# A change to a kernel

A Trainium2 kernel in raw Bass. Each change is traced through the code before it is run; then its result is given, and at the end why.

## The inputs

The reference program's inputs, by name, type and shape:

~~~text
x: float32 [8, 128, 256]
ctx_2048: float32 [8, 128, 256]
mask_SxS2_bc0: bool [128, 128]
mask_BxS2_bk0: bool [8, 128]
g_xattn: float32 [1]
g_ffn: float32 [1]
L0_xattn_Wq: float32 [256, 256]
L0_xattn_bq: float32 [256]
L0_xattn_Wk: float32 [64, 256]
L0_xattn_bk: float32 [64]
L0_xattn_Wv: float32 [64, 256]
L0_xattn_bv: float32 [64]
L0_xattn_Wo: float32 [256, 256]
L0_xattn_bo: float32 [256]
L0_ffn_router_w: float32 [256, 16]
L0_ffn_gate_w: float32 [16, 256, 96]
L0_ffn_up_w: float32 [16, 256, 96]
L0_ffn_down_w: float32 [16, 96, 256]
~~~

## The kernel

This version passes the check below. Parts that the changes do not touch are left out, as marked.

~~~python
import numpy as np
from contextlib import ExitStack
import concourse.bass as bass
from concourse import mybir
P = 128
NB = 8
L = 128
NT = NB * L
D = 256
DC = D // P
HD = 8
G = 8
R = 4
GH = G // 2
QR = GH * HD
NQ = 2
TH = NT // NQ
TPH = NB // NQ
E = 16
F = 96
EPS = 1e-5
BIG = float(2 ** 100)
SCALE = 1.0 / float(np.sqrt(np.float32(HD)))
VW = 32
KR = 3 * QR + 2 * G
KZ = 3
LEAD = 12
CH = NB * G
FT = E * F // P
WR = 2
GUC = 2 * DC * P
C_ID, C_G, C_IOTA, C_EPS, C_MH, C_ONE, C_N = 0, 128, 144, 160, 168, 176, 180
F32 = mybir.dt.float32
# ... lines 34 to 37 left out
ALU = mybir.AluOpType
ACT = mybir.ActivationFunctionType
X = mybir.AxisListType.X
# ... lines 41 to 53 left out
def expert_rows():
    e = np.arange(2 * E)[:, None] % E
    return (np.arange(FT * P)[None, :] // F == e).astype(np.bool_)
def build(nc, x, ctx_in, m_qk, m_pad, g_x, g_f, Wq, bq, Wk, bk, Wv, bv, Wo, bo, Rw, Gw, Uw, Dw, consts, pick, out):
    es = ExitStack()
    with es:
        def sb(name, shape, dt=F32):
            return es.enter_context(nc.sbuf_tensor(name, shape, dt))
        def sem(name):
            return es.enter_context(nc.semaphore(name))
# ... lines 64 to 66 left out
        x_sb = sb("x_sb", [P, NB, D])
        xb_sb = sb("xb_sb", [P, NB, D])
        c_sb = sb("c_sb", [P, NB, D])
# ... lines 70 to 73 left out
        NQW, NKW = DC * D, DC * P
# ... lines 75 to 77 left out
        wo = [sb(f"wo{i}", [P, DC, D], F32R) for i in range(2)]
# ... lines 79 to 81 left out
        cT = [sb(f"cT{i}", [P, DC, NT], F32R) for i in range(2)]
        NBC = 2 * R + 3
        bperm = sb("bperm", [NBC, P])
        bias = sb("bias", [P, 16])
        q4 = sb("q4", [P, 2, R, NT], F32R)
        k4 = sb("k4", [P, 2, NT], F32R)
        kz = sb("kz", [P, KZ, G, L], F32R)
        vT = sb("vT", [P, NT])
        vz = sb("vz", [P, NB, G, VW])
        mqk_u = sb("mqk_u", [P, L], U8)
        pad_u = sb("pad_u", [P, NB * L], U8)
        mqk = sb("mqk", [P, L])
        padf = sb("padf", [P, NB * L])
        cmask = sb("cmask", [P, NB, L], BF16)
        bo_b = sb("bo_b", [P, D])
        gate = sb("gate", [P, 2])
# ... lines 98 to 122 left out
        p_flat = pT[:].rearrange("p h j n -> p (h j n)")
        q_flat = q4[:].rearrange("p h r n -> p (h r n)")
        act_g = p_flat[:, 0:2 * TH].rearrange("p (s n) -> p s n", s=2)
        h_su = p_flat[:, 2 * TH:3 * TH]
        h_all = p_flat[:, 3 * TH:4 * TH]
        hh = q_flat[:, 0:2 * TH].rearrange("p (s n) -> p s n", s=2)
        hl = q_flat[:, 2 * TH:4 * TH].rearrange("p (s n) -> p s n", s=2)
        c2 = sb("c2", [P, NB, 2, E], F32R)
        pick_n = sb("pick_n", [2 * E, FT * P], U8)
        pick_r = w_t[:, 0:FT * P]
        cwT = w_t[:, FT * P:FT * P + NT]
        zero = sb("zero", [P, 1])
        def gu_view(t):
            return t[:, 0:WR * GUC].rearrange("p (s m c f) -> p s m c f", s=WR, m=2, c=DC)
        def d_view(t):
            return t[:, WR * GUC:WR * (GUC + D)].rearrange("p (s n) -> p s n", s=WR)
        c_flat = c_sb[:].rearrange("p b d -> p (b d)")
        cT_flat = [t[:].rearrange("p c n -> p (c n)") for t in cT]
        raw_gu, raw_d = gu_view(c_flat), d_view(c_flat)
        w_gu, w_d = [gu_view(t) for t in cT_flat], [d_view(t) for t in cT_flat]
        bank = [es.enter_context(nc.psum_tensor(f"bank{i}", [P, 512], F32)) for i in range(8)]
        d_cst, d_wkv, d_wq, d_wo, d_ctx, d_x, d_b, d_bo, d_mask, d_gate, d_rw, d_pick = (
            sem(n) for n in ("d_cst", "d_wkv", "d_wq", "d_wo", "d_ctx", "d_x", "d_b", "d_bo", "d_mask", "d_gate",
# ... lines 146 to 150 left out
        mask_ok = sem("mask_ok")
# ... lines 152 to 160 left out
        job_done = sem("job_done")
        job_hi = sem("job_hi")
        job_lo = sem("job_lo")
        mt_ok = sem("mt_ok")
        s_done = sem("s_done")
        max_ok = sem("max_ok")
        m_parts = sem("m_parts")
# ... lines 168 to 179 left out
        u_free = sem("u_free")
        a_ok = sem("a_ok")
        h_ok = sem("h_ok")
        y_done = sem("y_done")
        fin_ok = sem("fin_ok")
        PHASE_A = [("wkv",), ("c", 0, 0), ("c", 0, 1), ("wq",), ("x", 0, 0), ("x", 0, 1), ("bias",), ("kv", 0),
                   ("q", 0, 0), ("q", 0, 1), ("MT", 0)]
        AT_SLOT = {("vn", 0): 0, ("c", 1, 0): 1, ("c", 1, 1): 2, ("x", 1, 0): 3, ("x", 1, 1): 4, ("wo",): 6,
                   ("kv", 1): 8, ("q", 1, 0): 9, ("q", 1, 1): 11, ("vn", 1): 16}
        for b in range(NB):
            if b:
                AT_SLOT["MT", b] = G * b - 3
            AT_SLOT["TO", b, 0] = G * b + 7
            AT_SLOT["TO", b, 1] = G * b + 10
            AT_SLOT["AT", b] = G * b + 12
            AT_SLOT["WO", b] = G * b + 14
            AT_SLOT["YT", b] = G * b + 19
        ROUTE = {0: 48, 1: 77}
        for h, s in ROUTE.items():
            AT_SLOT["SC", h] = s
            AT_SLOT["SN", h] = s + 1
            AT_SLOT["CT", h] = s + 8
        ORDER = [(0, 0), (1, 0), (0, 1), (1, 1)] + [(t, h) for t in range(2, FT) for h in range(NQ)]
        LASTN = {t: max(n for n, (u, _) in enumerate(ORDER) if u == t) for t in range(FT)}
        UP_SLOT = {0: 64, 1: 67, 2: 78}
        CB_SLOT = {0: 65, 1: 68}
        DOWN_SLOT = {0: 69, 1: 72}
        SLOTS = 90
        for n, s in CB_SLOT.items():
            AT_SLOT["CB", n] = s
        LATER = sorted(AT_SLOT, key=lambda j: AT_SLOT[j])
        LATER += [("CB", n) for n in range(2, len(ORDER))]
        JOBS = PHASE_A + LATER
        NA = len(PHASE_A)
        jn = {j: n for n, j in enumerate(JOBS)}
        ALL = (0, 1, 2, 3)
# ... lines 216 to 220 left out
        ln = {j: n for n, j in enumerate(j for j in JOBS if j[0] != "MT")}
        def emptied(j):
            return (mt_ok, j[1] + 1) if j[0] == "MT" else (job_lo, ln[j] + 1)
        BANK = {j: 2 + n % 6 if n < NA - 1 else 6 + n % 2 for n, j in enumerate(JOBS)}
        def jbank(j):
            return bank[BANK[j]]
        def before(j):
            same = [k for k in JOBS[:jn[j]] if BANK[k] == BANK[j]]
            return same[-1] if same else None
        def jobs_at(s):
            return [j for j in LATER if AT_SLOT.get(j) == s]
        def takes_at(s):
            return ([(j, (2, 3)) for j in jobs_at(s - 2) if j[0] == "q"] +
                    [(j, (0, 1) if j[0] == "q" else ALL) for j in jobs_at(s - 1)])
        def toks(t):
            return slice(t * L, (t + 1) * L)
        def half(h):
            return slice(h * TH, (h + 1) * TH)
# ... lines 239 to 248 left out
        def _(sp):
            sp.dma_start(x_sb[:, 0:TPH, :], x[0:TPH].rearrange("b p d -> p b d")).then_inc(d_x, 16)
            sp.dma_start(c_sb[:, 0:TPH, :], ctx_in[0:TPH].rearrange("b p d -> p b d")).then_inc(d_ctx, 16)
            sp.dma_start(wq_n[:], Wq.rearrange("(o p) d -> p o d", p=P)).then_inc(d_wq, 16)
            def copy_keys(h):
                sp.wait_ge(job_hi, hn["kv", h] + 1)
                sp.dma_start(k4[QR:2 * QR, :, half(h)].bitcast(F32), k4[0:QR, :, half(h)].bitcast(F32)).then_inc(d_k4[h], 16)
            def copy_queries(h):
                for r in range(R):
                    sp.wait_ge(job_hi, hn["q", h, r // 2] + 2 * (r % 2 + 1))
                    sp.dma_start(q4[2 * QR:3 * QR, :, r, half(h)].bitcast(F32),
                                 q4[0:QR, :, r, half(h)].bitcast(F32)).then_inc(d_q4[h][r], 16)
# ... lines 261 to 267 left out
            copy_keys(0)
            copy_queries(0)
            sp.wait_ge(job_done, jn["c", 1, 1] + 1)
            for t in range(FT):
                if t >= WR:
                    sp.wait_ge(w_ok, t - WR + 1)
                s = t % WR
                for m, W in enumerate((Gw, Uw)):
# ... lines 276 to 290 left out
        def _(pool):
            n_own = [0]
            def step(ins):
                n_own[0] += 1
                ins.then_inc(pool_step, 1)
                pool.wait_ge(pool_step, n_own[0])
            def inverse_deviation(k, t0, n):
                pool.wait_ge(var_ok, k + 1)
                step(pool.tensor_tensor(vare[:, t0:t0 + n], mv[:, t0:t0 + n, 1], cst[:, C_EPS:C_EPS + n], ALU.add))
                pool.tensor_tensor(rstd[:, t0:t0 + n], vare[:, t0:t0 + n], cst[:, C_MH:C_MH + n],
                                   ALU.pow).then_inc(rstd_ok, 1)
# ... lines 302 to 310 left out
            def separate_keys(b):
                if b >= KZ:
                    pool.wait_ge(st_done, G * (b - KZ + 1))
                s = b % KZ
                for hf in range(2):
                    g = slice(GH * hf, GH * (hf + 1))
                    ins = pool.tensor_tensor(
                        kz[0:KR, s, g],
                        k4[0:KR, hf, toks(b)].bitcast(F32).unsqueeze(1).to_broadcast([KR, GH, L]),
                        cst[0:KR, C_G + GH * hf:C_G + GH * (hf + 1)].unsqueeze(2).to_broadcast([KR, GH, L]), ALU.mult)
                    ins.then_inc(kz_ok, 1)
            pool.wait_ge(masks_f, 2)
            pool.tensor_tensor(cmask[:], padf[:].rearrange("p (b k) -> p b k", b=NB),
                               mqk[:].unsqueeze(1).to_broadcast([P, NB, L]), ALU.add).then_inc(mask_ok, 1)
            pool.wait_ge(*emptied(("kv", 0)))
            pool.wait_ge(d_k4[0], 16)
            separate_keys(0)
            inverse_deviation(1, TPH, TPH)
            separate_keys(1)
            separate_keys(2)
            pool.wait_ge(tg_ok, 1)
            pool.wait_ge(d_bo, 16)
            step(pool.tensor_tensor(bo_b[:], bo_b[:], tg[:, 0:1].to_broadcast([P, D]), ALU.mult))
            pool.wait_ge(d_x, 32)
            pool.tensor_tensor(xb_sb[:], x_sb[:], bo_b[:].unsqueeze(1).to_broadcast([P, NB, D]), ALU.add).then_inc(xb_ok, 1)
            def split_weights(t):
                s = t % WR
                pool.wait_ge(d_raw[s], raw_count[t])
                if t == 0:
                    pool.wait_ge(job_done, jn["kv", 1] + 1)
                if t >= WR:
                    pool.wait_ge(y_done, LASTN[t - WR] + 1)
                gu = raw_gu[:, s]
                pool.tensor_tensor(w_gu[0][:, s], gu, zero[:].unsqueeze(2).unsqueeze(3).to_broadcast([P, 2, DC, P]), ALU.add)
                step(pool.tensor_tensor(w_d[0][:, s], raw_d[:, s], zero[:].to_broadcast([P, D]), ALU.add))
                pool.tensor_tensor(w_gu[1][:, s], gu, w_gu[0][:, s].bitcast(F32), ALU.subtract)
                pool.tensor_tensor(w_d[1][:, s], raw_d[:, s], w_d[0][:, s].bitcast(F32), ALU.subtract).then_inc(w_ok, 1)
            for b in range(NB):
# ... lines 349 to 357 left out
                    step(pool.memset(w_t[:, 0:FT * P + NT].bitcast(F32), 0.0))
                    pool.wait_ge(d_pick, 16)
                    pool.tensor_copy(pick_r[0:2 * E], pick_n[:]).then_inc(pick_ok, 1)
                if b in (3, 4):
                    split_weights(b - 3)
                inverse_deviation(NQ + b, b, 1)
            for t in range(WR, FT):
                split_weights(t)
        @block.scalar
        def _(sc):
            sc.dma_start(cst[:], consts).then_inc(d_cst, 16)
            sc.dma_start(wkv_n[0:64, :], Wk).then_inc(d_wkv, 16)
            sc.dma_start(wkv_n[64:128, :], Wv).then_inc(d_wkv, 16)
            for hf in range(2):
                sc.dma_start(bperm[hf * R:(hf + 1) * R, 0:QR].rearrange("r (g d) -> r g d", g=GH),
                             bq.rearrange("(h g r d) -> h r g d", h=2, g=GH, r=R)[hf]).then_inc(d_b, 16)
            sc.dma_start(bperm[2 * R:2 * R + 2, 0:QR], bk.rearrange("(h n) -> h n", h=2)).then_inc(d_b, 16)
            sc.dma_start(bperm[NBC - 1:NBC, :].rearrange("a (u n) -> a u n", u=2),
                         bv.rearrange("(a n) -> a n", a=1).unsqueeze(1).to_broadcast([1, 2, 64])).then_inc(d_b, 16)
            sc.dma_start(gate[:, 0:1], g_x.rearrange("(a n) -> a n", a=1).to_broadcast([P, 1])).then_inc(d_gate, 16)
            sc.dma_start(gate[:, 1:2], g_f.rearrange("(a n) -> a n", a=1).to_broadcast([P, 1])).then_inc(d_gate, 16)
            sc.dma_start(bo_b[:], bo.rearrange("(a n) -> a n", a=1).to_broadcast([P, D])).then_inc(d_bo, 16)
            sc.dma_start(pad_u[:], m_pad.rearrange("(a b) k -> a (b k)", a=1).to_broadcast([P, NB * L])).then_inc(d_mask, 16)
            sc.dma_start(mqk_u[:], m_qk).then_inc(d_mask, 16)
            def high(j, parts=ALL):
                sc.wait_ge(job_done, jn[j] + 1)
                ps, k = jbank(j), j[0]
                if k == "wkv":
                    ins = nc.scalar.copy(wkv[0], ps[:, 0:NKW].rearrange("p (c n) -> p c n", c=DC))
                elif k == "wq":
                    for c in range(DC):
                        ins = nc.scalar.copy(wq[0][:, c].rearrange("p (r g d) -> p r g d", r=R, g=G),
                                             ps[:, c * D:(c + 1) * D].rearrange("p (g r d) -> p r g d", g=G, r=R))
                elif k == "wo":
                    ins = nc.scalar.copy(wo[0][:], ps[:].rearrange("p (c n) -> p c n", c=DC))
                elif k in ("c", "x"):
                    ins = nc.scalar.copy((cT if k == "c" else xT)[0][:, j[2], half(j[1])], ps[:])
                elif k == "kv":
                    if j[1] == 0:
                        sc.wait_ge(pool_init, 1)
                    for hf in range(2):
                        ins = nc.scalar.activation(k4[0:QR, hf, half(j[1])], ps[QR * hf:QR * (hf + 1), :],
                                                   ACT.Identity, bias=bias[QR * hf:QR * (hf + 1), 2 * R + hf:2 * R + hf + 1])
                elif k == "q":
                    for i in parts:
                        hf, r, src = i % 2, 2 * j[2] + i // 2, QR * i
                        ins = nc.scalar.activation(q4[0:QR, hf, r, half(j[1])], ps[src:src + QR, :], ACT.Identity,
                                                   bias=bias[src:src + QR, hf * R + r:hf * R + r + 1])
                        if i != parts[-1]:
                            ins.then_inc(job_hi, 1)
                elif k == "MT":
                    rows = slice(3 * QR, KR)
                    src = ps[rows, :].rearrange("p (r q) -> p r q", r=R)
                    nc.scalar.copy(q4[rows, 0, :, toks(j[1])], src)
                    nc.scalar.copy(q4[rows, 1, :, toks(j[1])], src).then_inc(mt_ok, 1)
                    return
                elif k == "AT":
                    if j[1]:
                        sc.wait_ge(job_done, jn["WO", j[1] - 1] + 1)
                    ins = nc.scalar.copy(aT[0][:], ps[:, 0:D].rearrange("p (c q) -> p c q", c=DC))
                elif k == "YT":
                    ins = nc.scalar.copy(xT[0][:, :, toks(j[1])], ps[:, 0:D].rearrange("p (c q) -> p c q", c=DC))
                ins.then_inc(job_hi, 1)
            for j in PHASE_A:
                if j == ("kv", 0):
                    sc.wait_ge(d_gate, 32)
                    nc.scalar.activation(tg[:], gate[:], ACT.Tanh).then_inc(tg_ok, 1)
                    sc.wait_ge(*emptied(("bias",)))
                if j in hn:
                    high(j)
            high(("MT", 0))
            def copy_o(b, hf):
                sc.wait_ge(pv_done, 2 * b + hf + 1)
                if b:
                    sc.wait_ge(job_done, jn["TO", b - 1, hf] + 1)
                nc.scalar.copy(o_sb[:, hf], bank[4 + hf][:]).then_inc(o_ok, 1)
            def silu(n):
                sc.wait_ge(g_done, n + 1)
                if n >= 2:
                    sc.wait_ge(u_free, n - 1)
                nc.scalar.activation(act_g[:, n % 2], bank[0][:], ACT.Silu).then_inc(a_ok, 1)
            for s in range(SLOTS):
# ... lines 440 to 446 left out
                for j, parts in takes_at(s):
                    if j in hn or j[0] == "MT":
                        high(j, parts)
                if s % G == 6 and s < CH:
                    copy_o(s // G, 0)
                if s % G == 1 and G < s < CH + G:
                    copy_o(s // G - 1, 1)
                for h, at in ROUTE.items():
                    if s == at + 4:
                        sc.wait_ge(dif_ok, h + 1)
                        t = slice(h * TPH, (h + 1) * TPH)
                        nc.scalar.activation(e2[:, t], dif[:, t], ACT.Exp).then_inc(e2_ok, 1)
# ... lines 459 to 464 left out
        def _(ve):
            n_own = [0]
            def own(ins):
                n_own[0] += 1
                return ins.then_inc(vec, 1)
            def settle():
                ve.wait_ge(vec, n_own[0])
            def statistics(t0, n):
                for t in range(t0, t0 + n):
                    own(nc.vector.bn_stats(stats[:, t], x_sb[:, t]))
                settle()
                for t in range(t0, t0 + n):
                    ins = nc.vector.bn_aggr(mv[:, t], stats[:, t])
                ins.then_inc(var_ok, 1)
            def normalise(k, t0, n):
                ve.wait_ge(rstd_ok, k + 1)
                for t in range(t0, t0 + n):
                    ins = nc.vector.tensor_scalar(xn[:, t], x_sb[:, t], mv[:, t, 0:1], rstd[:, t:t + 1],
                                                  ALU.subtract, ALU.mult)
                ins.then_inc(xn_ok, 1)
            def minus(dst, ps, hi):
                return nc.vector.tensor_tensor(dst, ps, hi.bitcast(F32), ALU.subtract)
            def minus_biased(dst, ps, col, hi):
                return nc.vector.scalar_tensor_tensor(dst, ps, col, hi.bitcast(F32), ALU.add, ALU.subtract)
            def take(j, parts=ALL):
# ... lines 490 to 507 left out
                elif k == "kv":
                    s = half(j[1])
                    for hf in range(2):
                        minus_biased(k4[2 * QR:3 * QR, hf, s], ps[QR * hf:QR * (hf + 1), :],
                                     bias[0:QR, 2 * R + hf:2 * R + hf + 1], k4[0:QR, hf, s])
                    ins = nc.vector.tensor_scalar(vT[64:128, s], ps[64:128, :], bias[64:128, NBC - 1:NBC], None, ALU.add)
                elif k == "vn":
                    ve.wait_ge(pool_init, 3)
                    ins = nc.vector.tensor_copy(vz[:, j[1] * TPH:(j[1] + 1) * TPH, :, 0:HD],
# ... lines 517 to 571 left out
                                  bperm[0:2 * R + 2, 0:QR].unsqueeze(1).to_broadcast([2 * R + 2, P // QR - 1, QR])).then_inc(brow_ok, 1)
            take(("x", 0, 0))
            take(("x", 0, 1))
            take(("bias",))
            ve.wait_ge(d_mask, 32)
            nc.vector.tensor_scalar(mqk[:], mqk_u[:], -BIG, None, ALU.mult).then_inc(masks_f, 1)
            nc.vector.tensor_scalar(padf[:], pad_u[:], -BIG, None, ALU.mult).then_inc(masks_f, 1)
            for j in PHASE_A[7:NA - 1]:
                take(j)
            ve.wait_ge(d_x, 32)
            statistics(TPH, TPH)
            def row_max(n):
                r, hf = n % G // 2, n % 2
                ve.wait_ge(s_done, n + 1)
                if n >= G:
                    ve.wait_ge(m_parts, n // G)
                nc.vector.tensor_reduce(mneg[:, r, 4 * hf:4 * hf + 4], bank[n % 2][:].rearrange("p (g k) -> p g k", g=4),
                                        X, ALU.max, negate=True).then_inc(max_ok, 1)
            def max_parts(b):
                ve.wait_ge(max_ok, G * (b + 1))
                if b:
                    ve.wait_ge(job_done, jn["MT", b - 1] + 1)
                else:
                    ve.wait_ge(pool_init, 3)
                own(nc.vector.tensor_copy(mt[:, :, 3 * QR:3 * QR + G], mneg[:]))
                settle()
                nc.vector.tensor_tensor(mt[:, :, 3 * QR + G:KR], mneg[:], mt[:, :, 3 * QR:3 * QR + G].bitcast(F32), ALU.subtract).then_inc(m_parts, 1)
            def best_two(h):
                ve.wait_ge(*emptied(("SN", h)))
                tiles = range(h * TPH, (h + 1) * TPH)
                t4 = slice(h * TPH, (h + 1) * TPH)
                for t in tiles:
                    own(nc.vector.max(top[:, t], sn[:, t]))
                settle()
                nc.vector.tensor_tensor(dif[:, t4], top[:, t4, 1], top[:, t4, 0], ALU.subtract).then_inc(dif_ok, 1)
                for t in tiles:
                    own(nc.vector.max_index(topi[:, t], top[:, t], sn[:, t]))
                settle()
                own(nc.vector.tensor_copy(topf[:, t4, 0:2], topi[:, t4, 0:2]))
            def two_weights(h):
                t4 = slice(h * TPH, (h + 1) * TPH)
                ve.wait_ge(e2_ok, h + 1)
                own(nc.vector.tensor_scalar(den2[:, t4], e2[:, t4], 1.0, None, ALU.add))
                settle()
                own(nc.vector.reciprocal(w1[:, t4], den2[:, t4]))
                settle()
                own(nc.vector.tensor_scalar(w1[:, t4], w1[:, t4], tg[:, 1:2], None, ALU.mult))
                settle()
                own(nc.vector.tensor_tensor(w2[:, t4], w1[:, t4], e2[:, t4], ALU.mult))
                settle()
            def expert_weights(h):
                t4 = slice(h * TPH, (h + 1) * TPH)
                iota = cst[:, C_IOTA:C_IOTA + E]
                for t in range(h * TPH, (h + 1) * TPH):
                    own(nc.vector.tensor_scalar(cb1[:, t], iota, topf[:, t, 0:1], w1[:, t:t + 1], ALU.is_equal, ALU.mult))
                    own(nc.vector.tensor_scalar(cb2[:, t], iota, topf[:, t, 1:2], w2[:, t:t + 1], ALU.is_equal, ALU.mult))
                settle()
                own(nc.vector.tensor_tensor(comb[:, t4], cb1[:, t4], cb2[:, t4], ALU.add))
                settle()
                own(nc.vector.tensor_copy(c2[:, t4, 0], comb[:, t4]))
                settle()
                nc.vector.tensor_tensor(c2[:, t4, 1], comb[:, t4], c2[:, t4, 0].bitcast(F32), ALU.subtract).then_inc(c2_ok, 1)
            def hidden(n):
                ve.wait_ge(a_ok, n + 1)
                ve.wait_ge(u_done, n + 1)
                if n == 0:
                    ve.wait_ge(pv_done, 2 * NB)
                nc.vector.tensor_tensor(h_su, act_g[:, n % 2], bank[1][:], ALU.mult).then_inc(u_free, 1)
                j = ("CB", n)
                ve.wait_ge(u_free, n + 1)
                ve.wait_ge(job_done, jn[j] + 1)
                if n:
                    ve.wait_ge(h_ok, n)
                nc.vector.tensor_tensor(h_all, h_su, jbank(j)[:], ALU.mult).then_inc(job_lo, 1)
                ve.wait_ge(*emptied(j))
                if n >= 2:
                    ve.wait_ge(y_done, n - 1)
                own(nc.vector.tensor_copy(hh[:, n % 2], h_all))
                settle()
                nc.vector.tensor_tensor(hl[:, n % 2], h_all, hh[:, n % 2].bitcast(F32), ALU.subtract).then_inc(h_ok, 1)
            for n in range(G):
                row_max(n)
            max_parts(0)
            for n in range(G, LEAD):
                row_max(n)
            normalise(1, TPH, TPH)
            for s in range(SLOTS):
                if s + LEAD < CH:
                    row_max(s + LEAD)
                    if (s + LEAD) % G == G - 1:
                        max_parts((s + LEAD) // G)
                if s == 20:
                    ve.wait_ge(pool_init, 4)
                    ve.wait_ge(d_rw, 16)
                    own(nc.vector.tensor_copy(rw[0][:, :, 0:E], rw_n[:]))
                    settle()
                    nc.vector.tensor_tensor(rw[1][:, :, 0:E], rw_n[:], rw[0][:, :, 0:E].bitcast(F32), ALU.subtract).then_inc(rw_ok, 1)
                for j, parts in takes_at(s):
                    if j[0] == "CB":
                        hidden(j[1])
                    elif j[0] != "MT":
                        take(j, parts)
                if s % G == 2 and 2 * G <= s < 2 * G + CH:
                    b = s // G - 2
                    normalise(NQ + b, b, 1)
                for h, at in ROUTE.items():
                    if s == at + 3:
                        best_two(h)
                    if s == at + 5:
                        two_weights(h)
                    if s == at + 6:
                        expert_weights(h)
            for n in range(len(CB_SLOT), len(ORDER)):
                hidden(n)
                if n >= len(ORDER) - 1:
                    for y in range(NB // 2):
                        if y % 2 == 0:
                            ve.wait_ge(y_done, len(ORDER) - 1 + y // 2)
                        for t in (2 * y, 2 * y + 1):
                            ins = nc.vector.tensor_tensor(x_sb[:, t], bank[2 + y][:, t % 2 * D:(t % 2 + 1) * D], x_sb[:, t], ALU.add)
                        ins.then_inc(fin_ok, 1)
        @block.tensor
        def _(pe):
            def mm(dst, a, b, start, stop):
                return nc.tensor.matmul(dst, a, b, start=start, stop=stop, skip_group_check=True)
            def three(dst, st, mv_, chunks, first=True):
                terms = [(st[0], mv_[0]), (st[0], mv_[1]), (st[1], mv_[0])]
                last = None
                for c in range(chunks):
                    for k, (a, b) in enumerate(terms):
                        last = mm(dst, a(c), b(c), first and c == 0 and k == 0, c == chunks - 1 and k == 2)
                return last
            def job(j):
                if before(j) is not None:
                    pe.wait_ge(*emptied(before(j)))
                ps, k = jbank(j), j[0]
                if k == "bias":
                    pe.wait_ge(brow_ok, 1)
                    pe.wait_ge(d_cst, 16)
# ... lines 711 to 729 left out
                    for t in range(TPH):
                        ins = nc.tensor.transpose(ps[:, toks(t)], src[:, h * TPH + t, c * P:(c + 1) * P], ident)
                elif k == "vn":
                    pe.wait_ge(*emptied(("kv", j[1])))
                    for b in range(TPH):
                        ins = nc.tensor.transpose(ps[:, b * 64:(b + 1) * 64], vT[64:128, toks(j[1] * TPH + b)],
                                                  ident[64:128, 64:128])
# ... lines 737 to 787 left out
            def scores_q(n):
                b, r, hf = n // G, n % G // 2, n % 2
                if n >= 2:
                    pe.wait_ge(max_ok, n - 1)
                if n % G == 0:
                    pe.wait_ge(kz_ok, 2 * (b + 1))
                if b % TPH == 0 and hf == 0:
                    pe.wait_ge(*emptied(("q", b // TPH, r // 2)))
                    pe.wait_ge(d_q4[b // TPH][r], 16)
                s, g4, ps = b % KZ, slice(4 * hf, 4 * hf + 4), bank[n % 2]
                mm(ps[:], q4[0:3 * QR, hf, r, toks(b)], kz[0:3 * QR, s, g4].rearrange("p g k -> p (g k)"), True, False)
                mm(ps[:], ident_b[:], cmask[:, b].unsqueeze(1).to_broadcast([P, 4, L]), False, True).then_inc(s_done, 1)
            def scores_k(n):
                b, g = n // G, n % G
                if n >= 2:
                    pe.wait_ge(p_done, n - 1)
                if g == 0:
                    pe.wait_ge(*emptied(("MT", b)))
                s, ps = b % KZ, bank[2 + n % 2][:].rearrange("p (r q) -> p r q", r=R)
                mm(ps, cmask[:, b], ident_b[:].unsqueeze(1).to_broadcast([P, R, L]), True, False)
                mm(ps, kz[0:KR, s, g], q4[0:KR, g // GH, :, toks(b)], False, True).then_inc(st_done, 1)
            def weigh_values(b, hf):
                pe.wait_ge(p_done, G * b + 4 * hf + 4)
                if b:
                    pe.wait_ge(o_ok, 2 * (b - 1) + hf + 1)
                for j in range(4):
                    ins = mm(bank[4 + hf][VW * j:VW * (j + 1), :], vz[:, b, 4 * hf + j], pT[:, hf, j], True, True)
                ins.then_inc(pv_done, 1)
            def up(n):
                t, h = ORDER[n]
                s = t % WR
                pe.wait_ge(w_ok, t + 1)
                pe.wait_ge(*emptied(("YT", (h + 1) * TPH - 1)))
                if n == 0:
                    pe.wait_ge(max_ok, CH)
                for m, done, free in ((0, g_done, a_ok), (1, u_done, u_free)):
                    if n:
                        pe.wait_ge(free, n)
                    three(bank[m][:], [lambda c, i=i: w_gu[i][:, s, m, c] for i in range(2)],
                          [lambda c, i=i: xT[i][:, c, half(h)] for i in range(2)], DC).then_inc(done, 1)
            def down(n):
                t, h = ORDER[n]
                s = t % WR
                pe.wait_ge(h_ok, n + 1)
                if n == 0:
                    pe.wait_ge(p_done, CH)
                    pe.wait_ge(o_ok, 2 * NB)
                for u in range(TPH):
                    ins = three(bank[2 + (h * TPH + u) // 2][:, u % 2 * D:(u % 2 + 1) * D],
                                [lambda c, i=i: (hh, hl)[i][:, n % 2, toks(u)] for i in range(2)],
                                [lambda c, i=i: w_d[i][:, s] for i in range(2)], 1, first=(t == 0 and u % 2 == 0))
                ins.then_inc(y_done, 1)
            pe.wait_ge(mask_ok, 1)
            pe.wait_ge(pool_init, 3)
            for n in range(LEAD):
                scores_q(n)
                if n == G + 1:
                    job(("MT", 0))
            for s in range(SLOTS):
                if s < CH:
                    scores_k(s)
                if s + LEAD < CH:
                    scores_q(s + LEAD)
                if s % G == 5 and s < CH:
                    weigh_values(s // G, 0)
                if s % G == 0 and 0 < s <= CH:
# ... lines 854 to 859 left out
                for n, at in DOWN_SLOT.items():
                    if s == at:
                        down(n)
            first = len(DOWN_SLOT)
            for n in range(first, len(ORDER)):
                job(("CB", n))
                if n + 1 < len(ORDER):
                    up(n + 1)
                down(n)
_INS = ['x', 'ctx_2048', 'mask_SxS2_bc0', 'mask_BxS2_bk0', 'g_xattn', 'g_ffn', 'L0_xattn_Wq', 'L0_xattn_bq',
        'L0_xattn_Wk', 'L0_xattn_bk', 'L0_xattn_Wv', 'L0_xattn_bv', 'L0_xattn_Wo', 'L0_xattn_bo',
        'L0_ffn_router_w', 'L0_ffn_gate_w', 'L0_ffn_up_w', 'L0_ffn_down_w']
def kernel(**inputs):
# ... lines 873 to 876 left out
    for name in _INS:
        a = np.ascontiguousarray(inputs[name])
        arrays[f"in_{name}"] = a
        args.append(nc.dram_tensor(f"in_{name}", a.shape, mybir.dt.from_np(a.dtype), kind="ExternalInput").ap())
    c = shape_constants()
    arrays["shape_constants"] = c
    args.append(nc.dram_tensor("shape_constants", c.shape, F32, kind="ExternalInput").ap())
    c = expert_rows()
    arrays["expert_rows"] = c
    args.append(nc.dram_tensor("expert_rows", c.shape, U8, kind="ExternalInput").ap())
    args.append(nc.dram_tensor("out_0", (NB, L, D), F32, kind="ExternalOutput").ap())
# ... lines 888 to 891 left out
~~~

## The check

Each version is built for the chip and then run in the instruction-level simulator with its race detector on. The run must end, and the outputs must be finite and agree with the reference within bounds. A version can fail by a data race, a semaphore race, a deadlock, NaN or inf, wrong values, a read of memory that it has not written, or a refusal by the build. The simulator fills memory that was never written with NaN and refuses most reads of bytes that still belong to an earlier tile.

## Change 1, to the kernel above

~~~diff
--- before.py
+++ after.py
@@ -25,9 +25,10 @@
 KR = 3 * QR + 2 * G
 KZ = 3
 LEAD = 12
+PRE = 9
 CH = NB * G
 FT = E * F // P
-WR = 2
+WR = 3
 GUC = 2 * DC * P
 C_ID, C_G, C_IOTA, C_EPS, C_MH, C_ONE, C_N = 0, 128, 144, 160, 168, 176, 180
 F32 = mybir.dt.float32
@@ -123,8 +124,8 @@
         p_flat = pT[:].rearrange("p h j n -> p (h j n)")
         q_flat = q4[:].rearrange("p h r n -> p (h r n)")
         act_g = p_flat[:, 0:2 * TH].rearrange("p (s n) -> p s n", s=2)
-        h_su = p_flat[:, 2 * TH:3 * TH]
-        h_all = p_flat[:, 3 * TH:4 * TH]
+        h_su = p_flat[:, 2 * TH:4 * TH].rearrange("p (s n) -> p s n", s=2)
+        h_all = p_flat[:, 4 * TH:5 * TH]
         hh = q_flat[:, 0:2 * TH].rearrange("p (s n) -> p s n", s=2)
         hl = q_flat[:, 2 * TH:4 * TH].rearrange("p (s n) -> p s n", s=2)
         c2 = sb("c2", [P, NB, 2, E], F32R)
@@ -132,14 +133,12 @@
         pick_r = w_t[:, 0:FT * P]
         cwT = w_t[:, FT * P:FT * P + NT]
         zero = sb("zero", [P, 1])
-        def gu_view(t):
-            return t[:, 0:WR * GUC].rearrange("p (s m c f) -> p s m c f", s=WR, m=2, c=DC)
-        def d_view(t):
-            return t[:, WR * GUC:WR * (GUC + D)].rearrange("p (s n) -> p s n", s=WR)
-        c_flat = c_sb[:].rearrange("p b d -> p (b d)")
-        cT_flat = [t[:].rearrange("p c n -> p (c n)") for t in cT]
-        raw_gu, raw_d = gu_view(c_flat), d_view(c_flat)
-        w_gu, w_d = [gu_view(t) for t in cT_flat], [d_view(t) for t in cT_flat]
+        def gu_view(t, flat):
+            return t[:].rearrange(flat)[:, 0:WR * GUC].rearrange("p (s m c f) -> p s m c f", s=WR, m=2, c=DC)
+        raw_gu = gu_view(c_sb, "p b d -> p (b d)")
+        w_gu = [gu_view(t, "p c n -> p (c n)") for t in cT]
+        raw_d = padf[:, 0:WR * D].rearrange("p (s n) -> p s n", s=WR)
+        w_d = [sb(f"w_d{i}", [P, WR, D], F32R) for i in range(2)]
         bank = [es.enter_context(nc.psum_tensor(f"bank{i}", [P, 512], F32)) for i in range(8)]
         d_cst, d_wkv, d_wq, d_wo, d_ctx, d_x, d_b, d_bo, d_mask, d_gate, d_rw, d_pick = (
             sem(n) for n in ("d_cst", "d_wkv", "d_wq", "d_wo", "d_ctx", "d_x", "d_b", "d_bo", "d_mask", "d_gate",
@@ -161,6 +160,7 @@
         job_done = sem("job_done")
         job_hi = sem("job_hi")
         job_lo = sem("job_lo")
+        v_ok = sem("v_ok")
         mt_ok = sem("mt_ok")
         s_done = sem("s_done")
         max_ok = sem("max_ok")
@@ -184,31 +184,33 @@
         fin_ok = sem("fin_ok")
         PHASE_A = [("wkv",), ("c", 0, 0), ("c", 0, 1), ("wq",), ("x", 0, 0), ("x", 0, 1), ("bias",), ("kv", 0),
                    ("q", 0, 0), ("q", 0, 1), ("MT", 0)]
-        AT_SLOT = {("vn", 0): 0, ("c", 1, 0): 1, ("c", 1, 1): 2, ("x", 1, 0): 3, ("x", 1, 1): 4, ("wo",): 6,
+        AT_SLOT = {("vn", 0): 0, ("c", 1, 0): 1, ("c", 1, 1): 2, ("wo",): 3, ("x", 1, 0): 5, ("x", 1, 1): 6,
                    ("kv", 1): 8, ("q", 1, 0): 9, ("q", 1, 1): 11, ("vn", 1): 16}
+        NORM_SLOT = {}
         for b in range(NB):
             if b:
                 AT_SLOT["MT", b] = G * b - 3
-            AT_SLOT["TO", b, 0] = G * b + 7
-            AT_SLOT["TO", b, 1] = G * b + 10
-            AT_SLOT["AT", b] = G * b + 12
-            AT_SLOT["WO", b] = G * b + 14
-            AT_SLOT["YT", b] = G * b + 19
-        ROUTE = {0: 48, 1: 77}
-        for h, s in ROUTE.items():
-            AT_SLOT["SC", h] = s
-            AT_SLOT["SN", h] = s + 1
-            AT_SLOT["CT", h] = s + 8
-        ORDER = [(0, 0), (1, 0), (0, 1), (1, 1)] + [(t, h) for t in range(2, FT) for h in range(NQ)]
+            at = (7, 10, 12, 14, 18, 19) if b < NB - 1 else (7, 9, 11, 13, 15, 16)
+            for j, k in zip((("TO", b, 0), ("TO", b, 1), ("AT", b), ("WO", b), None, ("YT", b)), at):
+                if j:
+                    AT_SLOT[j] = G * b + k
+                else:
+                    NORM_SLOT[b] = G * b + k
+        ROUTE = {"SC": (48, 74), "SN": (49, 75), "best": (51, 76), "exp": (52, 77), "weights": (53, 77),
+                 "experts": (54, 78), "CT": (56, 79)}
+        for k in ("SC", "SN", "CT"):
+            for h in range(NQ):
+                AT_SLOT[k, h] = ROUTE[k][h]
+        ORDER = [(t, h) for h in range(NQ) for t in range(WR)] + [(t, h) for t in range(WR, FT) for h in range(NQ)]
         LASTN = {t: max(n for n, (u, _) in enumerate(ORDER) if u == t) for t in range(FT)}
-        UP_SLOT = {0: 64, 1: 67, 2: 78}
-        CB_SLOT = {0: 65, 1: 68}
-        DOWN_SLOT = {0: 69, 1: 72}
-        SLOTS = 90
+        UP_SLOT = {0: 64, 1: 66, 2: 70, 3: 75, 4: 77}
+        CB_SLOT = {0: 66, 1: 69, 2: 73, 3: 80}
+        DOWN_SLOT = {0: 68, 1: 71, 2: 76}
+        SLOTS = 82
         for n, s in CB_SLOT.items():
             AT_SLOT["CB", n] = s
         LATER = sorted(AT_SLOT, key=lambda j: AT_SLOT[j])
-        LATER += [("CB", n) for n in range(2, len(ORDER))]
+        LATER += [("CB", n) for n in range(len(CB_SLOT), len(ORDER))]
         JOBS = PHASE_A + LATER
         NA = len(PHASE_A)
         jn = {j: n for n, j in enumerate(JOBS)}
@@ -227,6 +229,10 @@
         def before(j):
             same = [k for k in JOBS[:jn[j]] if BANK[k] == BANK[j]]
             return same[-1] if same else None
+        def issued(s):
+            return PRE if s < 0 else min(CH, PRE + 2 * (s + 1), LEAD + s + 1)
+        def ahead(s):
+            return range(issued(s - 1), issued(s))
         def jobs_at(s):
             return [j for j in LATER if AT_SLOT.get(j) == s]
         def takes_at(s):
@@ -250,6 +256,17 @@
             sp.dma_start(x_sb[:, 0:TPH, :], x[0:TPH].rearrange("b p d -> p b d")).then_inc(d_x, 16)
             sp.dma_start(c_sb[:, 0:TPH, :], ctx_in[0:TPH].rearrange("b p d -> p b d")).then_inc(d_ctx, 16)
             sp.dma_start(wq_n[:], Wq.rearrange("(o p) d -> p o d", p=P)).then_inc(d_wq, 16)
+            for hf in range(2):
+                sp.dma_start(bperm[hf * R:(hf + 1) * R, 0:QR].rearrange("r (g d) -> r g d", g=GH),
+                             bq.rearrange("(h g r d) -> h r g d", h=2, g=GH, r=R)[hf]).then_inc(d_b, 16)
+            sp.dma_start(bperm[2 * R:2 * R + 2, 0:QR], bk.rearrange("(h n) -> h n", h=2)).then_inc(d_b, 16)
+            sp.dma_start(bperm[NBC - 1:NBC, :].rearrange("a (u n) -> a u n", u=2),
+                         bv.rearrange("(a n) -> a n", a=1).unsqueeze(1).to_broadcast([1, 2, 64])).then_inc(d_b, 16)
+            sp.dma_start(gate[:, 0:1], g_x.rearrange("(a n) -> a n", a=1).to_broadcast([P, 1])).then_inc(d_gate, 16)
+            sp.dma_start(gate[:, 1:2], g_f.rearrange("(a n) -> a n", a=1).to_broadcast([P, 1])).then_inc(d_gate, 16)
+            sp.dma_start(bo_b[:], bo.rearrange("(a n) -> a n", a=1).to_broadcast([P, D])).then_inc(d_bo, 16)
+            sp.dma_start(pad_u[:], m_pad.rearrange("(a b) k -> a (b k)", a=1).to_broadcast([P, NB * L])).then_inc(d_mask, 16)
+            sp.dma_start(mqk_u[:], m_qk).then_inc(d_mask, 16)
             def copy_keys(h):
                 sp.wait_ge(job_hi, hn["kv", h] + 1)
                 sp.dma_start(k4[QR:2 * QR, :, half(h)].bitcast(F32), k4[0:QR, :, half(h)].bitcast(F32)).then_inc(d_k4[h], 16)
@@ -268,6 +285,7 @@
             copy_keys(0)
             copy_queries(0)
             sp.wait_ge(job_done, jn["c", 1, 1] + 1)
+            sp.wait_ge(mask_ok, 1)
             for t in range(FT):
                 if t >= WR:
                     sp.wait_ge(w_ok, t - WR + 1)
@@ -325,9 +343,9 @@
             pool.wait_ge(*emptied(("kv", 0)))
             pool.wait_ge(d_k4[0], 16)
             separate_keys(0)
-            inverse_deviation(1, TPH, TPH)
             separate_keys(1)
             separate_keys(2)
+            inverse_deviation(1, TPH, TPH)
             pool.wait_ge(tg_ok, 1)
             pool.wait_ge(d_bo, 16)
             step(pool.tensor_tensor(bo_b[:], bo_b[:], tg[:, 0:1].to_broadcast([P, D]), ALU.mult))
@@ -339,7 +357,7 @@
                 if t == 0:
                     pool.wait_ge(job_done, jn["kv", 1] + 1)
                 if t >= WR:
-                    pool.wait_ge(y_done, LASTN[t - WR] + 1)
+                    pool.wait_ge(y_done, 2 * (LASTN[t - WR] + 1))
                 gu = raw_gu[:, s]
                 pool.tensor_tensor(w_gu[0][:, s], gu, zero[:].unsqueeze(2).unsqueeze(3).to_broadcast([P, 2, DC, P]), ALU.add)
                 step(pool.tensor_tensor(w_d[0][:, s], raw_d[:, s], zero[:].to_broadcast([P, D]), ALU.add))
@@ -358,7 +376,7 @@
                     step(pool.memset(w_t[:, 0:FT * P + NT].bitcast(F32), 0.0))
                     pool.wait_ge(d_pick, 16)
                     pool.tensor_copy(pick_r[0:2 * E], pick_n[:]).then_inc(pick_ok, 1)
-                if b in (3, 4):
+                if b in (3, 4, 5):
                     split_weights(b - 3)
                 inverse_deviation(NQ + b, b, 1)
             for t in range(WR, FT):
@@ -368,17 +386,6 @@
             sc.dma_start(cst[:], consts).then_inc(d_cst, 16)
             sc.dma_start(wkv_n[0:64, :], Wk).then_inc(d_wkv, 16)
             sc.dma_start(wkv_n[64:128, :], Wv).then_inc(d_wkv, 16)
-            for hf in range(2):
-                sc.dma_start(bperm[hf * R:(hf + 1) * R, 0:QR].rearrange("r (g d) -> r g d", g=GH),
-                             bq.rearrange("(h g r d) -> h r g d", h=2, g=GH, r=R)[hf]).then_inc(d_b, 16)
-            sc.dma_start(bperm[2 * R:2 * R + 2, 0:QR], bk.rearrange("(h n) -> h n", h=2)).then_inc(d_b, 16)
-            sc.dma_start(bperm[NBC - 1:NBC, :].rearrange("a (u n) -> a u n", u=2),
-                         bv.rearrange("(a n) -> a n", a=1).unsqueeze(1).to_broadcast([1, 2, 64])).then_inc(d_b, 16)
-            sc.dma_start(gate[:, 0:1], g_x.rearrange("(a n) -> a n", a=1).to_broadcast([P, 1])).then_inc(d_gate, 16)
-            sc.dma_start(gate[:, 1:2], g_f.rearrange("(a n) -> a n", a=1).to_broadcast([P, 1])).then_inc(d_gate, 16)
-            sc.dma_start(bo_b[:], bo.rearrange("(a n) -> a n", a=1).to_broadcast([P, D])).then_inc(d_bo, 16)
-            sc.dma_start(pad_u[:], m_pad.rearrange("(a b) k -> a (b k)", a=1).to_broadcast([P, NB * L])).then_inc(d_mask, 16)
-            sc.dma_start(mqk_u[:], m_qk).then_inc(d_mask, 16)
             def high(j, parts=ALL):
                 sc.wait_ge(job_done, jn[j] + 1)
                 ps, k = jbank(j), j[0]
@@ -418,6 +425,9 @@
                 elif k == "YT":
                     ins = nc.scalar.copy(xT[0][:, :, toks(j[1])], ps[:, 0:D].rearrange("p (c q) -> p c q", c=DC))
                 ins.then_inc(job_hi, 1)
+            def take_values(h):
+                nc.scalar.activation(vT[64:128, half(h)], jbank(("kv", h))[64:128, :], ACT.Identity,
+                                     bias=bias[64:128, NBC - 1:NBC]).then_inc(v_ok, 1)
             for j in PHASE_A:
                 if j == ("kv", 0):
                     sc.wait_ge(d_gate, 32)
@@ -425,6 +435,7 @@
                     sc.wait_ge(*emptied(("bias",)))
                 if j in hn:
                     high(j)
+            take_values(0)
             high(("MT", 0))
             def copy_o(b, hf):
                 sc.wait_ge(pv_done, 2 * b + hf + 1)
@@ -447,12 +458,14 @@
                 for j, parts in takes_at(s):
                     if j in hn or j[0] == "MT":
                         high(j, parts)
+                    if j == ("kv", 1):
+                        take_values(1)
                 if s % G == 6 and s < CH:
                     copy_o(s // G, 0)
                 if s % G == 1 and G < s < CH + G:
                     copy_o(s // G - 1, 1)
-                for h, at in ROUTE.items():
-                    if s == at + 4:
+                for h in range(NQ):
+                    if s == ROUTE["exp"][h]:
                         sc.wait_ge(dif_ok, h + 1)
                         t = slice(h * TPH, (h + 1) * TPH)
                         nc.scalar.activation(e2[:, t], dif[:, t], ACT.Exp).then_inc(e2_ok, 1)
@@ -508,9 +521,8 @@
                 elif k == "kv":
                     s = half(j[1])
                     for hf in range(2):
-                        minus_biased(k4[2 * QR:3 * QR, hf, s], ps[QR * hf:QR * (hf + 1), :],
-                                     bias[0:QR, 2 * R + hf:2 * R + hf + 1], k4[0:QR, hf, s])
-                    ins = nc.vector.tensor_scalar(vT[64:128, s], ps[64:128, :], bias[64:128, NBC - 1:NBC], None, ALU.add)
+                        ins = minus_biased(k4[2 * QR:3 * QR, hf, s], ps[QR * hf:QR * (hf + 1), :],
+                                           bias[0:QR, 2 * R + hf:2 * R + hf + 1], k4[0:QR, hf, s])
                 elif k == "vn":
                     ve.wait_ge(pool_init, 3)
                     ins = nc.vector.tensor_copy(vz[:, j[1] * TPH:(j[1] + 1) * TPH, :, 0:HD],
@@ -572,14 +584,12 @@
                                   bperm[0:2 * R + 2, 0:QR].unsqueeze(1).to_broadcast([2 * R + 2, P // QR - 1, QR])).then_inc(brow_ok, 1)
             take(("x", 0, 0))
             take(("x", 0, 1))
-            take(("bias",))
             ve.wait_ge(d_mask, 32)
             nc.vector.tensor_scalar(mqk[:], mqk_u[:], -BIG, None, ALU.mult).then_inc(masks_f, 1)
             nc.vector.tensor_scalar(padf[:], pad_u[:], -BIG, None, ALU.mult).then_inc(masks_f, 1)
-            for j in PHASE_A[7:NA - 1]:
-                take(j)
-            ve.wait_ge(d_x, 32)
-            statistics(TPH, TPH)
+            take(("bias",))
+            take(("kv", 0))
+            take(("q", 0, 0))
             def row_max(n):
                 r, hf = n % G // 2, n % 2
                 ve.wait_ge(s_done, n + 1)
@@ -631,35 +641,43 @@
                 own(nc.vector.tensor_copy(c2[:, t4, 0], comb[:, t4]))
                 settle()
                 nc.vector.tensor_tensor(c2[:, t4, 1], comb[:, t4], c2[:, t4, 0].bitcast(F32), ALU.subtract).then_inc(c2_ok, 1)
-            def hidden(n):
+            def gated(n):
                 ve.wait_ge(a_ok, n + 1)
                 ve.wait_ge(u_done, n + 1)
                 if n == 0:
                     ve.wait_ge(pv_done, 2 * NB)
-                nc.vector.tensor_tensor(h_su, act_g[:, n % 2], bank[1][:], ALU.mult).then_inc(u_free, 1)
+                if n >= 2:
+                    ve.wait_ge(job_lo, ln["CB", n - 2] + 1)
+                nc.vector.tensor_tensor(h_su[:, n % 2], act_g[:, n % 2], bank[1][:], ALU.mult).then_inc(u_free, 1)
+            def weigh(n):
                 j = ("CB", n)
                 ve.wait_ge(u_free, n + 1)
                 ve.wait_ge(job_done, jn[j] + 1)
                 if n:
                     ve.wait_ge(h_ok, n)
-                nc.vector.tensor_tensor(h_all, h_su, jbank(j)[:], ALU.mult).then_inc(job_lo, 1)
+                nc.vector.tensor_tensor(h_all, h_su[:, n % 2], jbank(j)[:], ALU.mult).then_inc(job_lo, 1)
                 ve.wait_ge(*emptied(j))
                 if n >= 2:
-                    ve.wait_ge(y_done, n - 1)
+                    ve.wait_ge(y_done, 2 * (n - 1))
                 own(nc.vector.tensor_copy(hh[:, n % 2], h_all))
                 settle()
                 nc.vector.tensor_tensor(hl[:, n % 2], h_all, hh[:, n % 2].bitcast(F32), ALU.subtract).then_inc(h_ok, 1)
-            for n in range(G):
+            for n in range(GH):
+                row_max(n)
+            take(("q", 0, 1))
+            for n in range(GH, G):
                 row_max(n)
             max_parts(0)
-            for n in range(G, LEAD):
+            for n in range(G, PRE):
                 row_max(n)
-            normalise(1, TPH, TPH)
+            ve.wait_ge(d_x, 32)
             for s in range(SLOTS):
-                if s + LEAD < CH:
-                    row_max(s + LEAD)
-                    if (s + LEAD) % G == G - 1:
-                        max_parts((s + LEAD) // G)
+                for n in ahead(s):
+                    row_max(n)
+                    if n % G == G - 1:
+                        max_parts(n // G)
+                if s == 0:
+                    statistics(TPH, TPH)
                 if s == 20:
                     ve.wait_ge(pool_init, 4)
                     ve.wait_ge(d_rw, 16)
@@ -668,28 +686,34 @@
                     nc.vector.tensor_tensor(rw[1][:, :, 0:E], rw_n[:], rw[0][:, :, 0:E].bitcast(F32), ALU.subtract).then_inc(rw_ok, 1)
                 for j, parts in takes_at(s):
                     if j[0] == "CB":
-                        hidden(j[1])
+                        weigh(j[1])
                     elif j[0] != "MT":
                         take(j, parts)
-                if s % G == 2 and 2 * G <= s < 2 * G + CH:
-                    b = s // G - 2
-                    normalise(NQ + b, b, 1)
-                for h, at in ROUTE.items():
-                    if s == at + 3:
+                if s == 3:
+                    normalise(1, TPH, TPH)
+                for b in range(NB):
+                    if s == NORM_SLOT[b]:
+                        normalise(NQ + b, b, 1)
+                for n, at in UP_SLOT.items():
+                    if s == at + 1:
+                        gated(n)
+                for h in range(NQ):
+                    if s == ROUTE["best"][h]:
                         best_two(h)
-                    if s == at + 5:
+                    if s == ROUTE["weights"][h]:
                         two_weights(h)
-                    if s == at + 6:
+                    if s == ROUTE["experts"][h]:
                         expert_weights(h)
-            for n in range(len(CB_SLOT), len(ORDER)):
-                hidden(n)
-                if n >= len(ORDER) - 1:
-                    for y in range(NB // 2):
-                        if y % 2 == 0:
-                            ve.wait_ge(y_done, len(ORDER) - 1 + y // 2)
-                        for t in (2 * y, 2 * y + 1):
-                            ins = nc.vector.tensor_tensor(x_sb[:, t], bank[2 + y][:, t % 2 * D:(t % 2 + 1) * D], x_sb[:, t], ALU.add)
-                        ins.then_inc(fin_ok, 1)
+            for n in range(len(DOWN_SLOT), len(ORDER)):
+                if n + 2 < len(ORDER):
+                    gated(n + 2)
+                if n + 1 < len(ORDER):
+                    weigh(n + 1)
+            for y in range(NB // 2):
+                ve.wait_ge(y_done, 2 * (len(ORDER) - NQ + y // 2) + y % 2 + 1)
+                for t in (2 * y, 2 * y + 1):
+                    ins = nc.vector.tensor_tensor(x_sb[:, t], bank[2 + y][:, t % 2 * D:(t % 2 + 1) * D], x_sb[:, t], ALU.add)
+                ins.then_inc(fin_ok, 1)
         @block.tensor
         def _(pe):
             def mm(dst, a, b, start, stop):
@@ -704,6 +728,8 @@
             def job(j):
                 if before(j) is not None:
                     pe.wait_ge(*emptied(before(j)))
+                    if before(j)[0] == "kv":
+                        pe.wait_ge(v_ok, before(j)[1] + 1)
                 ps, k = jbank(j), j[0]
                 if k == "bias":
                     pe.wait_ge(brow_ok, 1)
@@ -730,7 +756,7 @@
                     for t in range(TPH):
                         ins = nc.tensor.transpose(ps[:, toks(t)], src[:, h * TPH + t, c * P:(c + 1) * P], ident)
                 elif k == "vn":
-                    pe.wait_ge(*emptied(("kv", j[1])))
+                    pe.wait_ge(v_ok, j[1] + 1)
                     for b in range(TPH):
                         ins = nc.tensor.transpose(ps[:, b * 64:(b + 1) * 64], vT[64:128, toks(j[1] * TPH + b)],
                                                   ident[64:128, 64:128])
@@ -836,18 +862,18 @@
                     ins = three(bank[2 + (h * TPH + u) // 2][:, u % 2 * D:(u % 2 + 1) * D],
                                 [lambda c, i=i: (hh, hl)[i][:, n % 2, toks(u)] for i in range(2)],
                                 [lambda c, i=i: w_d[i][:, s] for i in range(2)], 1, first=(t == 0 and u % 2 == 0))
-                ins.then_inc(y_done, 1)
+                    if u % 2:
+                        ins.then_inc(y_done, 1)
             pe.wait_ge(mask_ok, 1)
             pe.wait_ge(pool_init, 3)
-            for n in range(LEAD):
+            for n in range(PRE):
                 scores_q(n)
-                if n == G + 1:
-                    job(("MT", 0))
+            job(("MT", 0))
             for s in range(SLOTS):
                 if s < CH:
                     scores_k(s)
-                if s + LEAD < CH:
-                    scores_q(s + LEAD)
+                for n in ahead(s):
+                    scores_q(n)
                 if s % G == 5 and s < CH:
                     weigh_values(s // G, 0)
                 if s % G == 0 and 0 < s <= CH:
@@ -860,11 +886,11 @@
                 for n, at in DOWN_SLOT.items():
                     if s == at:
                         down(n)
-            first = len(DOWN_SLOT)
-            for n in range(first, len(ORDER)):
-                job(("CB", n))
-                if n + 1 < len(ORDER):
-                    up(n + 1)
+            for n in range(len(DOWN_SLOT), len(ORDER)):
+                if n + 1 < len(ORDER) and n + 1 not in CB_SLOT:
+                    job(("CB", n + 1))
+                if n + 2 < len(ORDER) and n + 2 not in UP_SLOT:
+                    up(n + 2)
                 down(n)
 _INS = ['x', 'ctx_2048', 'mask_SxS2_bc0', 'mask_BxS2_bk0', 'g_xattn', 'g_ffn', 'L0_xattn_Wq', 'L0_xattn_bq',
         'L0_xattn_Wk', 'L0_xattn_bk', 'L0_xattn_Wv', 'L0_xattn_bv', 'L0_xattn_Wo', 'L0_xattn_bo',
~~~

### Trace

1. The hunks, in order.
 - Constants: `PRE = 9`, `WR = 3`.
 - `h_su` becomes two slots, `h_all` moves to `4*TH:5*TH` of `pT`.
 - Raw gate/up stay in `c_sb`, raw down moves into `padf`, and `w_d` gets its own tensors.
 - New semaphore `v_ok`.
 - Slot tables, `ORDER`, `NORM_SLOT` and `ROUTE` are rewritten; `issued`/`ahead` are added.
 - Small loads move from the scalar to the sync queue; sync waits `mask_ok`.
 - Pool: `inverse_deviation(1)` after the keys; the `y_done` wait is doubled; three early splits.
 - Scalar: `take_values` writes `vT`.
 - Vector: mask conversions, takes and statistics move; `hidden` splits into `gated` and `weigh`; the final adds get new counts.
 - Tensor: `v_ok` waits, `y_done` twice per `down`, a new prologue and tail.

2. Sizes. `GUC` = 512, so `WR*GUC` = 1536, within the 2048 elements of `c_sb` and of each `cT`. `raw_d` takes 768 of the 1024 in `padf`. `pT[:, hf, j]` streams R*L = 512 columns, so `p_flat` holds 4096 and `5*TH` = 2560 fits. `w_d` adds 2*3*256*4 = 6144 bytes per partition; the total cannot be formed from the printed lines.

3. Can raw down weights land in `padf` too early? Vector writes it, Pool reads it into `cmask` after `masks_f` 2, and that read increments `mask_ok`. `sp.wait_ge(mask_ok, 1)` stands before the load loop, which closes it. `c_sb` is guarded by `job_done` of ("c",1,1), and `cT` by `job_done` of ("kv",1) in `split_weights(0)`.

4. `take_values(0)` reads partitions 64:128 of the ("kv",0) bank while Vector may read 0:32 and 32:64. The Trainium skill's PSUM page says different quadrants of one bank may be accessed together, so there is no collision. The bias is ready: scalar waited `emptied(("bias",))`, and `high` waited for the job. An SBUF bias, a PSUM input and an SBUF output are legal for ScalarE.

5. Who may overwrite that bank before the scalar read ends? ("kv",0) is job 7, bank 3. The next writer is `scores_k(1)` in slot 1, which names no `v_ok`. Slot 0 issues ("vn",0), whose `pe.wait_ge(v_ok, 1)` precedes it on the same queue. ("kv",1) lies in bank 6 or 7, and its successor takes the added `v_ok` wait in `job`. ("vn",1) waits `v_ok` 2.

6. Prologue. PE issues scores 0..8. Scores 4 needs ("q",0,1) emptied; Vector takes it after `row_max(3)`, and `scores_q(4)` needs `max_ok` 3, so no cycle forms. `scores_q(8)` needs `kz_ok` 4; `separate_keys(1)` no longer sits behind statistics. `row_max(8)` follows `max_parts(0)`. `issued` gives 11, 13, 15, 16, 17 for s = 0..4, then s+13, reaching 64 at s = 51. Scores 12 in slot 1 needs `max_ok` 11, given by `row_max(10)` in slot 0. Number 15 comes at s = 3, so `max_parts(1)` precedes MT 1 at slot 5.

7. Statistics run at Vector slot 0 after `d_x` 32. Pool reaches `inverse_deviation(1)` after keys 0..2, none of which waits `st_done`. `normalise(1)` at slot 3 comes before ("x",1,0) at slot 5, whose takes finish by slot 7, before ("q",1,0) at 9. ("wo",) moves to slot 3; its job body and load are left out.

8. Late job order: TO(7,1) 65, CB0 66, YT6 67, AT7 67, WO7 69, CB1 69, YT7 72, CB2 73, SC1 74, SN1 75, CT1 79, CB3 80. The stable sort puts YT6 before AT7. AT7 needs CB0's bank empty: `weigh(0)` is Vector slot 67 and uses `gated(0)` from slot 65. YT7 needs `normalise(9)` at 71, after WO7's take at 70. TO(7,1) needs `copy_o(7,1)`, scalar slot 65, fed by `weigh_values(7,1)` at PE slot 64. No wait points forward.

9. Route for half 1: SN taken at 76, then `best_two`; exp on scalar at 77; `two_weights` at 77, `expert_weights` at 78, CT1 at 79, taken at 80. CB3 is expert tile (0,1) and the first to use half 1 weights; CB0..2 are half 0.

10. Feed-forward pipeline. Ups 64, 66, 70, 75, 77; gated 65, 67, 71, 76, 78; weigh 67, 70, 74, 81; downs 68, 71, 76. `up(4)` needs `u_free` 4 from `gated(3)` at 76. `gated(2)` reuses `h_su` slot 0 and waits for `weigh(0)`'s multiply through `job_lo`. `h_all` is guarded by `h_ok` n, and its first overlap with `pT` by `pv_done` 16 before `gated(0)`. `silu` slots are partly left out; its `u_free` n-1 wait covers `act_g`.

11. Tail. PE at n=3: CB4, up 5, down 3. Vector at n=3: gated 5, weigh 4. At n=4, PE issues CB5, up 6, down 4; up 6 needs `gated(5)` and `w_ok` 4. Could `w_ok` 4 wait on itself? `split_weights(3)` waits `y_done` 2*(3+1) = 8, reached by `down(3)`, already issued. `up(8)` needs split 4, after `down(4)`. At the end PE n=21 does CB22, up 23, down 21, and Vector does gated 23, weigh 22; n=22 leaves CB23 and `weigh(23)`.

12. Counts. `weigh(n)` waits `y_done` 2*(n-1), both increments of `down(n-2)`. The final adds wait 45, 46, 47, 48 with 24 entries: `down(22)` is (11,0), giving banks 2 and 3 at 45 and 46; `down(23)` gives banks 4 and 5. Each increment sits on the last matmul of its bank, and matmuls complete in program order.

13. Do accumulations still start cleanly? `first` holds for t = 0 and even u: `down(0)` clears banks 2 and 3, `down(3)` clears 4 and 5. The odd u finds cleared bits and overwrites. `down(0)` waited for `p_done` 64 and `o_ok` 16, so the attention contents were read. No later `down` clears them.

14. The moved loads keep their semaphores and still run before any sync wait printed ahead of them. Definitions of `d_raw` and `raw_count`, and the position of `copy_keys(1)` in the load loop, are left out.

15. No fault follows from the printed lines. The riskiest new access is scalar's read of the kv bank, closed by the `v_ok` waits in ("vn",0) and in `job`. The remaining doubt is SBUF space and unseen uses of the moved slots. The forecast is a pass.

Verdict before the run: it passes the check (chance of passing: 83 in 100).

### Result

The version passed the check.

## Why change 1 passed

A near version deadlocked:

~~~text
DeadlockException: Deadlock detected!
simulate(): machine quiescent with 27 timeline(s) still parked — deadlock:
  core 0 I-1786: parked on SemWait { wait: SyncWait { sync_type: semaphore, id: 120, ant_name: Some("kz_ok"), wait_mode: sem_ge_imm, wait_value: Some(4), wait_reg: None }, receive_overhead_ns: 29 }
  core 0 I-192: parked on SemWait { wait: SyncWait { sync_type: semaphore, id: 122, ant_name: Some("var_ok"), wait_mode: sem_ge_imm, wait_value: Some(2), wait_reg: None }, receive_overhead_ns: 35 }
[cut]
~~~

From that version to this one:

~~~diff
--- before.py
+++ after.py
@@ -344,7 +344,7 @@
             pool.wait_ge(d_k4[0], 16)
             separate_keys(0)
-            inverse_deviation(1, TPH, TPH)
             separate_keys(1)
             separate_keys(2)
+            inverse_deviation(1, TPH, TPH)
             pool.wait_ge(tg_ok, 1)
             pool.wait_ge(d_bo, 16)
~~~

It holds because Pool runs `separate_keys(1)` and `separate_keys(2)` before `inverse_deviation(1, TPH, TPH)`. The change moved Vector's `statistics(TPH, TPH)` from before all the row maxima into slot 0, behind `row_max(8)` of the prologue and rows 9 and 10 of `ahead(0)`. `row_max(8)` waits for `s_done` 9, so for `scores_q(8)`, whose `pe.wait_ge(kz_ok, 2 * (b + 1))` is 4 at b = 1. `separate_keys(0)` gives only 2; `separate_keys(1)` gives the rest. Neither it nor `separate_keys(2)` waits for statistics or for `st_done`, since b < `KZ`.

The near version kept `inverse_deviation(1, TPH, TPH)` between keys 0 and keys 1. Its `pool.wait_ge(var_ok, k + 1)` is the message's `var_ok` 2, and the parked `kz_ok` 4 is the PE wait. Pool waited for Vector, Vector for PE, PE for Pool. The message prints semaphores and values, not engines; the code supplies those, and with them the cycle is certain.

In the kernel before the change the same Pool order was safe, because `statistics(TPH, TPH)` stood ahead of `row_max(0)`. The deciding rule comes from the code: each engine's stream passes its waits in order, so a wait blocks every later increment of that stream.

On a chip. No chip run of this version is shown, and a pass in the simulator leaves that open.

The trace in hindsight. The forecast was right. Step 6 decided it: it set `kz_ok` 4 for `scores_q(8)` against the new Pool order. Step 7 added that Pool reaches `inverse_deviation(1)` after keys 0..2, none waiting `st_done`. Neither step followed the full ring through `var_ok` 2, and step 15 named the kv bank read as the riskiest place instead.



Step 2 could not total SBUF and step 14 left the `d_raw` and `raw_count` definitions open; the pass settles both for the build and the simulator only. Steps 5 and 8 relied on left-out PE lines for where jobs and `weigh_values(b, 1)` are issued inside a slot, step 7 on the left-out ("wo",) body, and step 10 on the left-out `silu` slots.

To carry over. When a producer such as `statistics` is moved later in one engine's stream, find every wait on its semaphore in the other streams, and check that no increment needed to reach the producer's new place stands behind that wait.
